# A change to a kernel

A Trainium2 kernel in raw Bass. Each change is traced through the code before it is run; then its result is given, and at the end why.

## The inputs

From the reference program:

~~~python
kernel_name = 'mk_xattn_seq_d1_seqx_r8_9db978'
~~~

The reference program's inputs, by name, type and shape:

~~~text
x: float32 [8, 56, 256]
ctx_2048: float32 [8, 1500, 256]
L0_xattn_ln1_scale: float32 [256]
L0_xattn_ln1_offset: float32 [256]
L0_xattn_wq1: float32 [256, 2048]
L0_xattn_bq1: float32 [2048]
L0_xattn_wk1: float32 [256, 2048]
L0_xattn_bk1: float32 [2048]
L0_xattn_wv1: float32 [256, 2048]
L0_xattn_bv1: float32 [2048]
L0_xattn_wo1: float32 [2048, 256]
L0_xattn_bo1: float32 [256]
L0_xattn_bias_k1: float32 [1, 1, 16, 128]
L0_xattn_bias_v1: float32 [1, 1, 16, 128]
L0_xattn_ln2_scale: float32 [256]
L0_xattn_ln2_offset: float32 [256]
L0_xattn_wq2: float32 [256, 2048]
L0_xattn_bq2: float32 [2048]
L0_xattn_wk2: float32 [256, 2048]
L0_xattn_bk2: float32 [2048]
L0_xattn_wv2: float32 [256, 2048]
L0_xattn_bv2: float32 [2048]
L0_xattn_wo2: float32 [2048, 256]
L0_xattn_bo2: float32 [256]
L0_xattn_bias_k2: float32 [1, 1, 16, 128]
L0_xattn_bias_v2: float32 [1, 1, 16, 128]
L0_xattn_ln_mlp_scale: float32 [256]
L0_xattn_ln_mlp_offset: float32 [256]
L0_xattn_w_fc1: float32 [256, 1024]
L0_xattn_b_fc1: float32 [1024]
L0_xattn_w_fc2: float32 [1024, 256]
L0_xattn_b_fc2: float32 [256]
~~~

## The kernel

This version passes the check below. Parts that the changes do not touch are left out, as marked.

~~~python
import concourse.bass as bass
from concourse import mybir
from contextlib import ExitStack
F32 = mybir.dt.float32
F32R = mybir.dt.float32r
ALU = mybir.AluOpType
ACT = mybir.ActivationFunctionType
X = mybir.AxisListType.X
ds = bass.ds
LAYERS, B, Q, D, H, K, T, F = 2, 8, 56, 256, 16, 128, 1500, 1024
P = 128
DC = D // P
ROWS = B * Q
RG = 4
RGP = ROWS // RG
FLAT = Q * H
TILES = FLAT // P
TQ = P // H
NT = B * TILES
# ... lines 20 to 25 left out
KEPT = (B - 1) * PIECES
BANK = 512
HALVES = 2
GT = (4, 3)
GROUPS = B * HALVES
STEPS = HALVES * NCT
LAYER_STEPS = B * STEPS
# ... lines 33 to 40 left out
QUARTER, QUARTERS = 32, 4
MOVES = QUARTERS * QUARTERS
TURNED = GROUPS - 1
# ... lines 44 to 50 left out
HI, LO = 0, 1
TERMS = ((HI, HI), (HI, LO), (LO, HI))
# ... lines 53 to 57 left out
INIT = 4
LN_CHAIN = 5
EXTRA = 80
LAST_HEAD = (H - 1) * TQ
# ... lines 62 to 64 left out
def build(nc, x_rows, ctx_nat, ctx_tr, weights, cols, out_bias, head_rows, value_rows,
          ident_in, mask_in, pick_in, dk_rows, lb_flat, out):
    stack = ExitStack()
    with stack:
# ... lines 69 to 76 left out
        def sem(name):
            return stack.enter_context(nc.semaphore(name))
        qt_at = place_at[0]
        qt = sb("qt", [P, NT, DC, P], F32)
# ... lines 81 to 87 left out
        rden = sb("rden", [P, NT], F32)
        pn_extra = sb("pn_extra", [P, NT], F32)
        mx_part = sb("mx_part", [P, BLOCKS, GT[0] * BLOCKS], F32)
        mx_all = sb("mx_all", [P, GT[0] * BLOCKS], F32)
        g_cols = sb("g_cols", [P, DC, H], F32)
        cq = sb("cq", [H, LAYERS], F32)
        dv = sb("dv", [EXTRA, LAYERS, K], F32)
        mask = sb("mask", [EXTRA, H], F32)
        pick = sb("pick", [P, TQ, EXTRA], F32)
# ... lines 97 to 105 left out
        p80 = sb("p80", [EXTRA, ROWS], F32R)
# ... lines 107 to 109 left out
        assert place_at[0] - at_turn == GT[0] * D * 4
# ... lines 111 to 114 left out
        slots = [sb("slots0", [XT, NCT, GT[0] * P], F32)]
        at_slots1 = place_at[0]
        slots.append(sb("slots1", [XT, NCT, GT[1] * P], F32))
        at_qs = place_at[0]
        qs = [sb("qs0", [P, 2, DC, GT[0] * P], F32R)]
        at_qs1 = place_at[0]
        qs.append(sb("qs1", [P, 2, DC, GT[1] * P], F32R))
        at_max = place_at[0]
        t_max = [sb(f"t_max{h}", [P, GT[h] * P], F32) for h in range(HALVES)]
        pt = sb("pt", [XT, 2, RING, GT[0] * P], F32R)
        on = sb("on", [P, GT[0], D + 2], F32)
# ... lines 126 to 137 left out
        dvm = [sb(f"dvm{u}", [EXTRA, K], F32R) for u in range(4)]
        dv80 = sb("dv80", [EXTRA, K], F32R)
# ... lines 140 to 144 left out
        oth = [sb(f"oth{s}", [P, 2, DC, ROWS], F32R) for s in range(2)]
# ... lines 146 to 154 left out
        turn = sb("turn", [P, GT[0], D], F32)
        place_at[0] = qt_at
        hrow = sb("hrow", [H, 3, LAYERS, K], F32)
        vrow = sb("vrow", [EXTRA, 2, LAYERS, K], F32)
        hdiff = sb("hdiff", [H, LAYERS, K], F32)
        hprod = sb("hprod", [H, LAYERS, K], F32)
        psum = stack.enter_context(nc.psum_tensor("psum", [P, 8 * BANK], F32))
        bank = [psum[:, i * BANK:(i + 1) * BANK] for i in range(8)]
        S_BANK = [bank[0], bank[1]]
        O_BANK = [bank[2 + j] for j in range(GT[0])]
        O_LAST = [bank[j] for j in range(GT[1])]
        NB_BANK, MT_BANK, OT_BANK = bank[6], bank[7], bank[7]
        OT_LAST = bank[1]
        PICK_BANK, LB_BANK, IDLE_BANK = bank[2], bank[4], bank[1]
        LN_BANK = [bank[7], bank[2]]
# ... lines 170 to 173 left out
        Y_BANK = [bank[3], bank[4], bank[6], bank[5]]
        zeroed, filled = sem("zeroed"), sem("filled")
        x_in = [sem(f"x_in{g}") for g in range(RG)]
        tables_in, consts_in, bo_in = sem("tables_in"), sem("consts_in"), sem("bo_in")
# ... lines 178 to 196 left out
        first_qs_hi, first_qs_lo = sem("first_qs_hi"), sem("first_qs_lo")
        most_qs_hi = sem("most_qs_hi")
        s_mm, copied, max_done = sem("s_mm"), sem("copied"), sem("max_done")
        mt_turned, mt_reduced, mt_gathered = sem("mt_turned"), sem("mt_reduced"), sem("mt_gathered")
        max_spread = sem("max_spread")
        shift_ready, rows_set = sem("shift_ready"), sem("rows_set")
        sub_done, exp_hi, exp_done = sem("sub_done"), sem("exp_hi"), sem("exp_done")
        pt_lo, pv_mm = sem("pt_lo"), sem("pv_mm")
        rden_ready, pn_ready = sem("rden_ready"), sem("pn_ready")
        on_act, on_dve = sem("on_act"), sem("on_dve")
        ot_mm, ot_out, ot_last = sem("ot_mm"), sem("ot_out"), sem("ot_last")
        turned, moved = sem("turned"), sem("moved")
# ... lines 209 to 214 stand in the diff
        out_written = sem("out_written")
        settled = sem("settled")
        N_TABLES, N_CONSTS = 2, 2
        def settle(eng):
            eng.sem_inc(settled, 1)
# ... lines 220 to 226 stand in the diff
                    oth_lo, c_lo, xb_ready],
            "pool": [zeroed, setup_step, nat_lo, tr_lo, w_lo, ln_pow, qs_hi, qs_lo, pt_lo, dv80_step, dvm_ready],
        }
        def start(eng, name):
            for counter in started_by[name]:
                eng.sem_inc(counter, INIT)
        qt_tiles = qt[:].rearrange("p n c r -> p c n r")
        def head_rows_of(h):
            return qt[:].rearrange("p n c (h e) -> p c n h e", h=H, e=TQ)[:, :, :, ds(h, 1)].rearrange(
                "p c n a e -> p c n (a e)")
        def of_tiles(ap):
            return ap.rearrange("p (n r) -> p n r", r=P)
        def by_tile(ap):
            return ap.rearrange("p c (n e) -> p c n e", e=TQ)
# ... lines 241 to 251 left out
        def as_f32(ap):
            return ap.bitcast(F32)
        def piece_views(p):
            nat = ctx[0:CT, ds(p * (PCT * NAT_W) + N_TR, PCT * NAT_W)].rearrange("p (t d) -> p t d", t=PCT)
            tr = ctx[:, 0:N_TR].rearrange("p (c h t) -> p c h t", c=DC, h=2)[:, :, :, ds(p * PT_COLS, PT_COLS)]
            return nat[:, :, 0:D], nat[:, :, D + 2:NAT_W], tr[:, :, HI], tr[:, :, LO]
# ... lines 258 to 261 left out
        def split_weights(h, part, c):
            return pt[0:keys_of(c), part, c % RING, 0:GT[h] * P]
        def scores(h, k, first=False):
            of_step = FIRST_BANKS[k % 4] if first and k < FIRST_WIDE else S_BANK[k % 2]
            return of_step[0:CT, 0:GT[h] * P]
        def shift(h, c):
            return NB_BANK[0:keys_of(c), 0:GT[h] * P]
        def most_heads(ap):
            return ap.rearrange("p (n r) -> p n r", r=P)[:, :, 0:LAST_HEAD]
        def last_head(ap):
            return ap.rearrange("p c (n r) -> p c n r", r=P)[:, :, :, LAST_HEAD:P]
        def lagging(k, lag):
            i = k - lag
            h, c = divmod(i % STEPS, NCT)
            return i, h, c
        def batch_at(l, b):
# ... lines 278 to 283 stand in the diff
            def load_weight(job, u, products):
                sp.wait_ge(w_lo, INIT + job - 3)
                settle(sp)
                if products is not None:
                    sp.wait_ge(gp_ready, INIT + products)
                    settle(sp)
                sp.dma_start(w_raw[u][:], weights[ds(job, 1)].rearrange("a p n -> (a p) n")).then_inc(w_in[u], 16)
            def load_bias(m):
                sp.wait_ge(xb_ready, INIT + m * RG)
                sp.dma_start(bo[:], out_bias[m:m + 1, :].rearrange("a n -> (a n)").partition_broadcast(RGP)).then_inc(
                    bo_in, 16)
            def load_dk_first(m):
                sp.wait_ge(gp_used, INIT + m * H)
# ... lines 297 to 302 left out
            def load_nat(batch, n, p):
                sp.wait_ge(nat_lo, INIT + n)
                settle(sp)
                sp.dma_start(nat_stage[:], ctx_nat[ds(batch, 1), ds(p, 1)].rearrange(
                    "a b t c d -> (a b t) c d")).then_inc(nat_in, 16)
            def load_tr(batch, n, p):
                sp.wait_ge(tr_lo, INIT + n)
                settle(sp)
# ... lines 311 to 326 left out
            for l in range(LAYERS):
                sp.wait_ge(c_mm, INIT + l * H)
                settle(sp)
# ... lines 330 to 345 left out
                def extra_row(b, h):
                    return lb_flat[l:l + 1, ds(batch_at(l, b) * FLAT + h * GT[0] * P, GT[h] * P)]
                def load_extra(b, h, first):
                    if not first:
                        sp.wait_ge(mt_turned, INIT + l * GROUPS + b * 2 + (h - 1))
                        settle(sp)
                    sp.dma_start(t_max[h][CT:XT, :], extra_row(b, h)).then_inc(max_row_in[h], 16)
                    if not first:
                        sp.wait_ge(pt_lo, INIT + l * LAYER_STEPS + b * STEPS + (h * NCT - STEPS + 1))
                        settle(sp)
                    sp.dma_start(slots[h][CT:XT, 0, :], extra_row(b, h)).then_inc(slot_row_in[h], 16)
                def move_context(b, h, quarters=range(QUARTERS)):
                    sp.wait_ge(turned, INIT + l * TURNED + b * 2 + (h + 1))
                    settle(sp)
                    for rows in quarters:
                        for dims in range(QUARTERS):
                            source = turn[rows * QUARTER:(rows + 1) * QUARTER, 0:GT[h]].rearrange(
                                "p j (c q r) -> p j c q r", c=DC, q=QUARTERS)[:, :, :, dims].rearrange(
                                "p j c r -> p (j c) r")
                            goal = qt[dims * QUARTER:(dims + 1) * QUARTER,
                                      ds(batch_at(l, b) * TILES + h * GT[0], GT[h])].rearrange(
                                "p n c (q r) -> p n c q r", q=QUARTERS)[:, :, :, rows].rearrange(
                                "p n c r -> p (n c) r")
                            sp.dma_start(goal, source).then_inc(moved, 16)
                def batch_loads(b, first, last):
# ... lines 371 to 373 left out
                    if not last:
                        load_tr(batch_at(l, b + 1), tr, 0)
                    if not first:
                        move_context(b - 1, 0, range(2))
                        load_nat(batch_at(l, b), nat + 1, 1)
                        move_context(b - 1, 0, range(2, QUARTERS))
                        load_nat(batch_at(l, b), nat + 2, 2)
                    if not last:
                        load_extra(b + 1, 0, False)
                    if not first:
                        load_nat(batch_at(l, b), nat + 3, 3)
                    if not last:
                        load_tr(batch_at(l, b + 1), tr + 1, 1)
                    if not first:
                        move_context(b - 1, 1, range(2))
                    if not last:
                        load_tr(batch_at(l, b + 1), tr + 2, 2)
                    if not first:
                        move_context(b - 1, 1, range(2, QUARTERS))
                    if not last:
                        load_nat(batch_at(l, b + 1), nat + PIECES, 0)
                        load_tr(batch_at(l, b + 1), tr + 3, 3)
                sp.wait_ge(lb_rows_ready, INIT + l + 1)
                sp.dma_start(lb_flat[l:l + 1, :].rearrange("a (n h e) -> (a h) n e", h=H, e=TQ),
                             lb_rows[:].rearrange("h (n e) -> h n e", e=TQ)).then_inc(lb_written, 16)
# ... lines 399 to 402 left out
                if l == 0:
                    sp.dma_start(mask[:], mask_in).then_inc(consts_in, 16)
                    sp.dma_start(pick[:], pick_in).then_inc(consts_in, 16)
                batch_loads(0, True, False)
                with sp.Fori(1, B - 1) as b:
                    batch_loads(b, False, False)
                batch_loads(B - 1, False, True)
                sp.wait_ge(pt_lo, INIT + l * LAYER_STEPS + (LAYER_STEPS - NCT))
                settle(sp)
                for u in range(4):
                    load_weight(l * JOBS + (H + u), u, l * H + (H - 3 + u))
                move_context(B - 1, 0)
                if l + 1 < LAYERS:
                    sp.wait_ge(moved, INIT + (l + 1) * (TURNED * MOVES * 16))
# ... lines 417 to 428 left out
        def _(pool):
            def weight_lo(job, u):
                pool.wait_ge(w_hi, INIT + job + 1)
                settle(pool)
                nc.gpsimd.tensor_tensor(w[u][:, LO, :], w_raw[u][:], as_f32(w[u][:, HI, :]),
                                        ALU.subtract).then_inc(w_lo, 1)
            def nat_part_lo(n, p):
# ... lines 436 to 438 left out
                settle(pool)
                nc.gpsimd.tensor_tensor(lo_part, nat_stage[:], as_f32(hi_part), ALU.subtract).then_inc(nat_lo, 1)
            def tr_part_lo(n, p):
                hi_part, lo_part = piece_views(p)[2:]
                pool.wait_ge(tr_hi, INIT + n + 1)
                settle(pool)
                nc.gpsimd.tensor_tensor(lo_part, tr_stage[:], as_f32(hi_part), ALU.subtract).then_inc(tr_lo, 1)
            def split_q(b, h, half, n):
                src = qt_tiles[:, half, ds(b * TILES + h * GT[0], GT[h])]
                nc.gpsimd.tensor_copy(of_tiles(qs[h][:, HI, half]), src).then_inc(qs_hi, 1)
                pool.wait_ge(qs_hi, INIT + n + 1)
                settle(pool)
                nc.gpsimd.tensor_tensor(of_tiles(qs[h][:, LO, half]), src, of_tiles(as_f32(qs[h][:, HI, half])),
                                        ALU.subtract).then_inc(qs_lo, 1)
            def norm(m):
                pool.wait_ge(ln_chain, INIT + m * LN_CHAIN + 1)
                settle(pool)
# ... lines 456 to 459 left out
            nat = as_f32(ctx[:, N_TR:N_TR + N_NAT]).rearrange("p (t d) -> p t d", t=NCT)
            pool.wait_ge(setup_step, INIT + 1)
            settle(pool)
            nc.gpsimd.memset(nat[96:P, 0, :], 0.0).then_inc(setup_step, 1)
            pool.wait_ge(setup_step, INIT + 2)
            settle(pool)
            nc.gpsimd.memset(nat[:, :, D:D + 2], 1.0).then_inc(setup_step, 1)
            pool.wait_ge(setup_step, INIT + 3)
            settle(pool)
            nc.gpsimd.memset(nat[0:CT, :, D + 1], 0.0).then_inc(setup_step, 1)
            pool.wait_ge(setup_step, INIT + 4)
            settle(pool)
# ... lines 472 to 479 left out
            for l in range(LAYERS):
# ... lines 481 to 490 left out
                def weights_lo(b, i, h, c):
                    pool.wait_ge(exp_done, INIT + l * LAYER_STEPS + b * STEPS + (i + 1))
                    settle(pool)
                    nc.gpsimd.tensor_tensor(split_weights(h, LO, c), logits(h, c),
                                            as_f32(split_weights(h, HI, c)), ALU.subtract).then_inc(pt_lo, 1)
                def batch_steps(b, first, last):
                    pieces = l * KEPT + b * PIECES
                    for k in range(STEPS):
# ... lines 499 to 501 left out
                        if k in SPLIT_SECOND:
                            half = SPLIT_SECOND.index(k)
                            if half == 0:
                                pool.wait_ge(s_mm, INIT + l * LAYER_STEPS + b * STEPS + 1)
                                settle(pool)
                            split_q(batch_at(l, b), 1, half, l * (2 * GROUPS - 2) + b * 4 + half)
# ... lines 508 to 510 left out
                        if k in TR_STEPS and not last:
# ... lines 512 to 516 left out
                        for half in range(DC):
                            if k == SPLIT_NEXT[0 if first else half] and not last:
                                if half == 0:
                                    pool.wait_ge(s_mm, INIT + l * LAYER_STEPS + b * STEPS + NCT)
                                    settle(pool)
                                split_q(batch_at(l, b + 1), 0, half, l * (2 * GROUPS - 2) + b * 4 + 2 + half)
                batch_steps(0, True, False)
                with pool.Fori(1, B - 1) as b:
                    batch_steps(b, False, False)
                batch_steps(B - 1, False, True)
                for k in range(SUB_LAG):
                    i, h, c = lagging(k, SUB_LAG)
                    weights_lo(B, i, h, c)
                pool.wait_ge(pt_lo, INIT + (l + 1) * LAYER_STEPS)
                settle(pool)
# ... lines 532 to 535 left out
                settle(pool)
                nc.gpsimd.tensor_tensor(dv80[32:64], dv_l[32:64], as_f32(dv80[32:64]),
                                        ALU.subtract).then_inc(dv80_step, 1)
                pool.wait_ge(dv80_step, INIT + l * 2 + 2)
                def mask_values(h, u):
                    nc.gpsimd.tensor_tensor(dvm[u][:], as_f32(dv80[:]), mask[:, ds(h, 1)].to_broadcast([EXTRA, K]),
                                            ALU.mult).then_inc(dvm_ready, 1)
                pool.wait_ge(consts_in, 16 * N_CONSTS)
# ... lines 544 to 547 left out
                pool.wait_ge(oth_lo, INIT + l * H + 2)
                for u in range(2, 4):
                    weight_lo(l * JOBS + (H + u), u)
                with pool.Fori(0, QUADS - 1) as quad:
                    for u in range(4):
                        weight_lo(l * JOBS + quad * 4 + (H + 4 + u), u)
                        pool.wait_ge(c_mm, INIT + l * H + quad * 4 + (u + 1))
                        settle(pool)
# ... lines 556 to 566 left out
        def _(pe):
            mm = nc.tensor.matmul
            def keep_busy(n):
                for _ in range(n):
                    mm(IDLE_BANK[:, 0:P], filler[:], filler[:], start=True, stop=True)
            def norm_transposes(m):
                for g in range(RG):
                    pe.wait_ge(xn_act if g % 2 else xn_dve, INIT + m * (RG // 2) + g // 2 + 1)
                    settle(pe)
                    for c in range(DC):
                        last = nc.tensor.transpose(LN_BANK[c][:, g * RGP:(g + 1) * RGP],
                                                   xn[:, g, c * P:(c + 1) * P], ident[0:RGP, 0:RGP])
                        if g == RG - 1:
                            last.then_inc(xt_mm, 1)
            def first_blocks(m, job, banks, done):
                def term(u, a, part, c):
                    return mm(banks[u][:, 0:ROWS], w[u][:, a, c * P:(c + 1) * P], ht[:, part, c, :],
                              start=(a, part, c) == (HI, HI, 0), stop=(part, c) == (LO, DC - 1))
                pe.wait_ge(w_hi, INIT + job + 2)
# ... lines 586 to 589 left out
                for u in range(2):
                    pe.wait_ge(w_lo, INIT + job + u + 1)
                    for c in range(DC):
                        term(u, LO, HI, c)
                for c in range(DC):
                    pe.wait_ge(h_lo, INIT + m * DC + c + 1)
                    for u in range(2):
                        last = term(u, HI, LO, c)
                        if c == DC - 1:
                            last.then_inc(done, 1)
            def residual(m):
                pe.wait_ge(xb_ready, INIT + m * RG + RG)
                for g in range(RG):
# ... lines 603 to 609 stand in the diff
                        counter, value = ready[m]
# ... lines 611 to 617 stand in the diff
                project(Q_BANK[u][:, 0:ROWS], u, job, lambda m, c: ht[:, m, c, :], None, False).then_inc(q_mm, 1)
            def carried_queries(u, n):
                bank_of = QP_BANK[u % 2]
                def term(a, m, c):
                    return mm(bank_of[c][:, 0:ROWS], w[u][:, a, D + c * P:D + (c + 1) * P], qh[u][:, m, :],
                              start=(a, m) == (HI, HI), stop=(a, m) == (HI, LO))
                pe.wait_ge(qp_out, INIT + 2 * (n - 1))
                pe.wait_ge(q_hi, INIT + n + 1)
                for c in range(DC):
                    for a in (HI, LO):
                        term(a, HI, c)
                pe.wait_ge(q_lo, INIT + n + 1)
                for c in range(DC):
                    term(HI, LO, c).then_inc(qp_mm if c == 0 else w_used, 1)
            def score_chunk(h, c, k, first, first_of=None):
                R = GT[h] * P
                terms = [(half, a, m) for half in range(DC) for a, m in TERMS]
                if first_of is not None:
                    terms = [(half, a, m) for m in (HI, LO) for half in range(DC) for a in (HI, LO)[:2 - m]]
                for half, a, m in terms:
                    if first_of is not None and (half, a) == (0, HI):
                        pe.wait_ge(first_qs_lo if m else first_qs_hi, INIT + first_of + 1)
                    last = mm(scores(h, k, first), ctx_tr_chunk(half, a, c), qs[h][:, m, half, 0:R],
                              start=(half, a, m) == terms[0], stop=(half, a, m) == terms[-1])
                last.then_inc(s_mm, 1)
            def context_of_high(h, c, j, out_bank):
                hi = split_weights(h, HI, c)[:, j * P:(j + 1) * P]
                mm(out_bank[:, 0:D + 2], hi, ctx_nat_hi(c), start=(c == 0), stop=False, skip_group_check=True)
                mm(out_bank[:, 0:D], hi, ctx_nat_lo(c), start=False, stop=False, skip_group_check=True)
            def context_of_low(h, c, j, out_bank):
                lo = split_weights(h, LO, c)[:, j * P:(j + 1) * P]
                return mm(out_bank[:, 0:D + 2], lo, ctx_nat_hi(c), start=False, stop=(c == NCT - 1),
                          skip_group_check=True)
            def context_transposes(j0, j1, out_bank):
                n = j1 - j0
                for half in range(DC):
                    for j in range(j0, j1):
                        at = (half * n + (j - j0)) * P
                        last = nc.tensor.transpose(out_bank[:, at:at + P], on[:, j, half * P:(half + 1) * P], ident[:])
                last.then_inc(ot_mm, 1)
            def head_context(u, n, job, extra):
                s = u % 2
                pe.wait_ge(c_lo, INIT + n - 3)
                if extra:
                    project(C_BANK[u][:, 0:ROWS], u, job, lambda m, c: oth[s][:, m, c, :],
                            ((oth_hi, INIT + n + 1), (oth_lo, INIT + n + 1)), True).then_inc(oth_used, 1)
                    pe.wait_ge(dvm_ready, INIT + n + 1)
# ... lines 665 to 675 stand in the diff
                    mm(C_BANK[u][:, 0:ROWS], dvm[u][:], p80[:], start=False, stop=True).then_inc(c_mm, 1)
            def row_group(u, g, first, last_head, terms=TERMS):
                rows = slice(g * RGP, (g + 1) * RGP)
                for a, m in terms:
                    last = mm(Y_BANK[g][0:RGP, 0:D], cs[u][:, a, rows], w[u][:, m, D:2 * D],
                              start=first and (a, m) == (HI, HI), stop=last_head and (a, m) == (LO, HI))
                return last
            def output_rows(u, n, first):
                pe.wait_ge(c_hi, INIT + n + 1)
                for g in range(RG):
                    row_group(u, g, first, False, TERMS[:2])
                pe.wait_ge(c_lo, INIT + n + 1)
                for g in range(RG):
                    last = row_group(u, g, False, False, TERMS[2:])
                last.then_inc(w_used, 1)
            def last_output_rows(n):
# ... lines 692 to 697 left out
                for g in range(2, RG):
                    row_group(2, g, False, False)
                    last = row_group(3, g, False, True)
                    if g == 2:
                        last.then_inc(y_mm, 1)
                last.then_inc(w_used, 2)
            def output_quad(n, job, extra, first, last_quad):
                for u in range(4):
                    if not (last_quad and u >= 2):
                        head_context((u + 2) % 4, n + (u + 2), job + (u + 2), extra)
# ... lines 708 to 716 left out
            for l in range(LAYERS):
                def extra_logits():
                    pe.wait_ge(gp_used, INIT + (l + 1) * H)
                    settle(pe)
                    pe.wait_ge(q_lo, INIT + (l + 1) * H)
                    for c in range(DC):
                        last = mm(LB_BANK[0:H, 0:ROWS], g_cols[:, c, :], ht32[:, c, :],
                                  start=(c == 0), stop=(c == DC - 1))
                    last.then_inc(lb_mm, 1)
# ... lines 726 to 738 left out
                def group_contexts(b, i, h, c, out_banks, tail_exp):
                    if h == 0 and c % PCT == 0:
                        pe.wait_ge(nat_lo, INIT + l * KEPT + b * PIECES + (i // STEPS) * PIECES + c // PCT + 1)
                    order = (3, 0, 1, 2) if h == 0 else range(GT[h])
                    if tail_exp is not None:
# ... lines 744 to 746 left out
                    for j in order:
                        if c == 0 and j == 3:
                            pe.wait_ge(on_dve, INIT + l * (3 * B) + b * 3 + (i // STEPS) * 3 - 1)
                        elif c == 0 and out_banks is O_LAST and j < 2:
                            pe.wait_ge(copied, INIT + (l + 1) * LAYER_STEPS)
                        elif c == 0 and out_banks is O_LAST:
                            pe.wait_ge(on_act, INIT + (l + 1) * (2 * GROUPS) - 3)
                        elif c == 0 and j in (0, 2):
                            pe.wait_ge(on_act, INIT + l * (2 * GROUPS) + b * 4 + (i // NCT) * 2 + j // 2 - 1)
                        elif c == 0 and j == 1:
                            pe.wait_ge(on_dve, INIT + l * (3 * B) + b * 3 + (i // STEPS) * 3 + h)
                        context_of_high(h, c, j, out_banks[j])
                        if tail_exp is None:
                            last = context_of_low(h, c, j, out_banks[j])
                    if tail_exp is not None:
                        pe.wait_ge(pt_lo, INIT + l * LAYER_STEPS + b * STEPS + (i + 1))
                        for j in order:
                            last = context_of_low(h, c, j, out_banks[j])
                    last.then_inc(pv_mm, 1)
                def batch_steps(b, first, tail):
                    for k in range(PV_LAG if tail else STEPS):
                        h, c = divmod(k, NCT)
                        before = (b - 1 if h == 0 else b, 1 - h)
                        group = l * GROUPS + b * 2 + h
                        if not tail:
# ... lines 772 to 774 left out
                            if c == 0 and not (first and h == 0):
                                pe.wait_ge(qs_lo, INIT + l * (2 * GROUPS - 2) + b * 4 + 2 * h)
# ... lines 777 to 780 left out
                            i, ph, pc = lagging(n + PV_LAG, PV_LAG)
                            if i >= 0 or not first:
                                group_contexts(b, i, ph, pc, O_LAST if tail and ph else O_BANK,
                                               k - (PV_LAG - SUB_LAG) if tail and k >= PV_LAG - SUB_LAG else None)
                batch_steps(0, True, False)
                with pe.Fori(1, B) as b:
                    batch_steps(b, False, False)
                batch_steps(B, False, True)
                pe.wait_ge(on_act, INIT + (l + 1) * (2 * GROUPS) - 2)
                pe.wait_ge(on_dve, INIT + (l + 1) * (3 * B) - 1)
                residual(l)
                pe.wait_ge(on_act, INIT + (l + 1) * (2 * GROUPS) - 1)
                pe.wait_ge(on_dve, INIT + (l + 1) * (3 * B))
# ... lines 794 to 808 stand in the diff
                output_quad(heads + 4 * (QUADS - 1), jobs + 4 * (QUADS - 1), True, False, True)
                keep_busy(15)
                norm_transposes(l + 1)
                keep_busy(4)
            pe.wait_ge(c_lo, INIT + LAYERS * H - 2)
            first_blocks(LAYERS, LAYERS * JOBS, C_BANK, c_mm)
            output_quad(LAYERS * H, LAYERS * JOBS, False, True, False)
            output_quad(LAYERS * H + 4, LAYERS * JOBS + 4, False, False, True)
        @block.scalar
        def _(act):
            go = nc.scalar.activation
            def weight_hi(job, u, n_raw):
                act.wait_ge(w_in[u], n_raw * 16 + 16)
                act.wait_ge(w_used, INIT + job - 3)
                go(w[u][:, HI, :], w_raw[u][:], ACT.Copy).then_inc(w_hi, 1)
            def norm_rows(m):
                act.wait_ge(ln_chain, INIT + m * LN_CHAIN + LN_CHAIN)
                for g in range(1, RG, 2):
                    go(xn[:, g, :], Y_BANK[g][0:RGP, 0:D] if m else xres[:, g, :], ACT.Identity,
                       bias=ln_b[:, g:g + 1], scale=ln_r[:, g:g + 1]).then_inc(xn_act, 1)
            def norm(m):
                at = m * (2 * DC) + COL_LN
                act.wait_ge(xt_mm, INIT + m * DC + DC)
                go(ht[:, HI, 0, :], LN_BANK[0][:, 0:ROWS], ACT.Identity, bias=col[:, ds(at + DC, 1)],
                   scale=col[:, ds(at, 1)]).then_inc(h_hi, 1)
                act.wait_ge(h32_ready, INIT + m * DC + 1)
                go(ht[:, HI, 1, :], ht32[:, 1, :], ACT.Copy).then_inc(h_hi, 1)
# ... lines 836 to 841 left out
            go(act_ready[:], filler[:, 0:1], ACT.Copy)
            for u in range(3):
                act.wait_ge(w_in[u], 16)
                go(w[u][:, HI, :], w_raw[u][:], ACT.Copy).then_inc(w_hi, 1)
# ... lines 846 to 849 left out
            for l in range(LAYERS):
                first_at = batch_at(l, 0) * TILES
                def query_hi(u, h):
                    act.wait_ge(q_mm, INIT + l * H + h + 1)
                    go(qh[u][:, HI, :], Q_BANK[u][:, 0:ROWS], ACT.Identity,
                       bias=col[:, ds(l * H + h + COL_BQ, 1)]).then_inc(q_hi, 1)
                def query_quad(quad, last_quad):
                    for u in range(4):
# ... lines 858 to 864 left out
                        if last_quad and u == 3:
                            act.wait_ge(qp_out, INIT + l * (2 * H) + 2 * (H - 1))
                            act.wait_ge(gp_used, INIT + (l + 1) * H)
                            for half in range(DC):
                                go(most_heads(qs[0][:, HI, half]), qt_tiles[:, half, first_at:first_at + GT[0], 0:LAST_HEAD],
                                   ACT.Copy).then_inc(most_qs_hi, 1)
                        act.wait_ge(qp_mm, INIT + l * H + h + 1)
                        for c in range(DC):
                            if c == 1:
                                act.wait_ge(w_used, INIT + l * JOBS + h + 1)
                            go(head_rows_of(h)[:, c], QP_BANK[u % 2][c][:, 0:ROWS].rearrange("p (n e) -> p n e", e=TQ),
                               ACT.Copy, scale=SCALE).then_inc(qp_out, 1)
# ... lines 877 to 881 left out
                go(last_head(qs[0][:, HI]), qt_tiles[:, :, first_at:first_at + GT[0], LAST_HEAD:P], ACT.Copy).then_inc(first_qs_hi, 1)
                def weights_hi(b, i, h, c, tail=False):
                    act.wait_ge(sub_done, INIT + l * LAYER_STEPS + b * STEPS + (i + 1))
                    act.wait_ge(pv_mm, INIT + l * LAYER_STEPS + b * STEPS + (i + 1 - RING))
                    rounded = go(split_weights(h, HI, c), logits(h, c), ACT.Exp)
                    if tail:
                        rounded.then_inc(exp_hi, 1)
                    go(logits(h, c), logits(h, c), ACT.Exp).then_inc(exp_done, 1)
                def normalized(b, h, out_banks):
                    act.wait_ge(rden_ready, INIT + l * GROUPS + b * 2 + (h + 1))
                    act.wait_ge(turned, INIT + l * TURNED + b * 2 + h)
                    for j in range(0, GT[h], 2):
                        go(on[:, j], out_banks[j][:, 0:D + 2], ACT.Copy,
                           scale=rden[:, ds(batch_at(l, b) * TILES + (h * GT[0] + j), 1)]).then_inc(on_act, 1)
                def copy_first(n):
# ... lines 897 to 899 left out
                    if n == NCT - 1:
                        act.wait_ge(max_done, INIT + l * GROUPS * (NCT - 1) + (NCT - 1))
                    else:
                        act.wait_ge(s_mm, INIT + l * LAYER_STEPS + (n + 1))
                    go(slot(h, c), scores(h, n, True), ACT.Copy).then_inc(copied, 1)
                def batch_steps(b, first, tail):
                    for k in range(PV_LAG if tail else STEPS):
                        h, c = divmod(k, NCT)
                        group = l * GROUPS + b * 2 + h
# ... lines 909 to 920 left out
                        if not first and not tail:
# ... lines 922 to 924 left out
                                act.wait_ge(max_done, INIT + group * (NCT - 1) + c)
                            go(slot(h, c), scores(h, k), ACT.Copy).then_inc(copied, 1)
                        if tail and k == 11:
                            weight_hi(l * JOBS + H, 0, l * 8 + 4)
                batch_steps(0, True, False)
                with act.Fori(1, B) as b:
                    batch_steps(b, False, False)
                batch_steps(B, False, True)
                act.wait_ge(moved, INIT + ((l + 1) * TURNED - 1) * (MOVES * 16))
                early, late = (slice(0, NT - TILES), slice(NT - TILES, NT)) if l == 0 else (slice(TILES, NT), slice(0, TILES))
                for s in range(2):
                    go(by_tile(oth[s][:, HI])[:, :, early], head_rows_of(s)[:, :, early],
                       ACT.Copy).then_inc(oth_early, 1)
# ... lines 938 to 953 stand in the diff
                def context_hi(h, s, free):
                    act.wait_ge(oth_used, INIT + free)
                    go(by_tile(oth[s][:, HI]), head_rows_of(h), ACT.Copy).then_inc(oth_hi, 1)
                def head_context(u, h):
                    act.wait_ge(c_mm, INIT + l * H + h + 1)
                    go(cs[u][:, HI, :], C_BANK[u][:, 0:ROWS], ACT.Identity,
                       bias=col[:, ds(l * H + h + COL_BV, 1)]).then_inc(c_hi, 1)
                for u in range(2):
                    context_hi(u + 2, u, l * H + (u + 1))
                    head_context(u, u)
                def output_quad(quad, first_quad, last_quad):
                    for u in range(4):
                        if first_quad and u == 0:
# ... lines 967 to 980 left out
                for g in range(RG):
                    go(xres[:, g, :], Y_BANK[g][0:RGP, 0:D], ACT.Copy).then_inc(saved, 1)
            def gelu(f):
# ... lines 984 to 986 left out
                go(g32[f % 2][:], C_BANK[f % 4][:, 0:ROWS], ACT.Gelu,
                   bias=col[:, COL_B1 + f:COL_B1 + f + 1]).then_inc(g32_ready, 1)
                act.wait_ge(g32_ready, INIT + f + 1)
                go(cs[f % 4][:, HI, :], g32[f % 2][:], ACT.Copy).then_inc(c_hi, 1)
# ... lines 991 to 995 left out
        def _(dve):
# ... lines 997 to 1004 left out
            def norm(m, while_waiting):
# ... lines 1006 to 1017 left out
                for g in range(0, RG, 2):
                    V.tensor_scalar(xn[:, g, :], rows_of(m, g), ln_mv[:, g, 0:1], ln_r[:, g:g + 1],
                                    ALU.subtract, ALU.mult).then_inc(xn_dve, 1)
# ... lines 1021 to 1030 left out
                for c in range(DC):
                    dve.wait_ge(h_hi, INIT + m * DC + c + 1)
                    V.tensor_tensor(ht[:, LO, c, :], ht32[:, c, :], as_f32(ht[:, HI, c, :]),
                                    ALU.subtract).then_inc(h_lo, 1)
# ... lines 1035 to 1047 left out
            def rows_complete(n, jobs, g):
                if g < RG - 1:
                    dve.wait_ge(y_mm, INIT + n * (RG - 1) + g + 1)
                else:
                    dve.wait_ge(w_used, INIT + jobs)
            def output_statistics(m, jobs):
                for g in range(RG):
                    rows_complete(m - 1, jobs, g)
# ... lines 1056 to 1073 left out
            def bias_differences():
                dve.wait_ge(hrow_in, 16)
                V.tensor_tensor(hdiff[:], hrow[:, 0], hrow[:, 1], ALU.subtract).then_inc(dk_ready, 1)
# ... lines 1077 to 1080 left out
            def value_difference():
                dve.wait_ge(vrow_in, 3 * 16)
                V.tensor_tensor(dv[:], vrow[:, 0], vrow[:, 1], ALU.subtract).then_inc(dv_ready, 1)
# ... lines 1084 to 1091 left out
            for l in range(LAYERS):
                first_at = batch_at(l, 0) * TILES
                def query_lo(u, h):
                    dve.wait_ge(q_hi, INIT + l * H + h + 1)
                    V.scalar_tensor_tensor(qh[u][:, LO, :], Q_BANK[u][:, 0:ROWS], col[:, ds(l * H + h + COL_BQ, 1)],
                                           as_f32(qh[u][:, HI, :]), ALU.add, ALU.subtract).then_inc(q_lo, 1)
# ... lines 1098 to 1120 left out
                for half in range(DC):
                    dve.wait_ge(most_qs_hi, INIT + l * DC + half + 1)
                    V.tensor_tensor(most_heads(qs[0][:, LO, half]), qt_tiles[:, half, first_at:first_at + GT[0], 0:LAST_HEAD],
                                    most_heads(as_f32(qs[0][:, HI, half])), ALU.subtract)
                dve.wait_ge(first_qs_hi, INIT + l + 1)
                V.tensor_tensor(last_head(qs[0][:, LO]), qt_tiles[:, :, first_at:first_at + GT[0], LAST_HEAD:P],
                                last_head(as_f32(qs[0][:, HI])), ALU.subtract).then_inc(first_qs_lo, 1)
# ... lines 1128 to 1134 left out
                def shifted(b, i, h, c):
                    if c == 0:
                        dve.wait_ge(copied, INIT + l * LAYER_STEPS + b * STEPS + (i + NCT))
                        dve.wait_ge(slot_row_in[h], (l * B + b) * 16 + (i // STEPS + 1) * 16)
                        dve.wait_ge(shift_ready, INIT + l * GROUPS + b * 2 + (i // NCT + 1))
                    V.tensor_tensor(logits(h, c), logits(h, c), shift(h, c), ALU.subtract).then_inc(sub_done, 1)
                def chunk_max(b, k, h, c, first):
                    done = (l * GROUPS + b * 2 + h) * (NCT - 1)
# ... lines 1143 to 1154 left out
                def turned_max(b, h):
                    group = l * GROUPS + b * 2 + h
                    n, R = GT[h] * BLOCKS, GT[h] * P
                    dve.wait_ge(max_done, INIT + (group + 1) * (NCT - 1))
                    dve.wait_ge(max_row_in[h], (l * B + b) * 16 + 16)
# ... lines 1160 to 1163 left out
                def gathered_max(b, h):
                    group = l * GROUPS + b * 2 + h
                    n = GT[h] * BLOCKS
# ... lines 1167 to 1170 left out
                def group_max(b, h):
                    group = l * GROUPS + b * 2 + h
                    n = GT[h] * BLOCKS
# ... lines 1174 to 1177 left out
                def spread_max(b, h):
                    group = l * GROUPS + b * 2 + h
                    n, R = GT[h] * BLOCKS, GT[h] * P
# ... lines 1181 to 1184 left out
                def normalized(b, h, out_banks):
                    group = l * GROUPS + b * 2 + h
                    at, n = tiles_of(batch_at(l, b), h), GT[h]
                    dve.wait_ge(pv_mm, INIT + (group + 1) * NCT)
                    first_bank = 0 if out_banks is O_LAST else 2
# ... lines 1190 to 1193 left out
                    for j in range(1, n, 2):
                        V.tensor_scalar(on[:, j], out_banks[j][:, 0:D + 2], rden[:, ds(batch_at(l, b) * TILES + (h * GT[0] + j), 1)],
                                        None, ALU.mult).then_inc(on_dve, 1)
                def extra_weights(b, h):
                    dve.wait_ge(on_act, INIT + l * (2 * GROUPS) + b * 4 + (2 * h + 2))
                    dve.wait_ge(on_dve, INIT + l * (3 * B) + b * 3 + (2 + h))
                    V.tensor_copy(pn_extra[:, tiles_of(batch_at(l, b), h)], on[:, 0:GT[h], D + 1]).then_inc(pn_ready, 1)
                def turn_context(b, h):
                    extra_weights(b, h)
                    dve.wait_ge(moved, INIT + (l * TURNED + b * 2 + h) * (MOVES * 16))
                    V.transpose(turn[:, 0:GT[h]], on[:, 0:GT[h], 0:D]).then_inc(turned, 1)
                def batch_steps(b, first, last, tail):
                    pieces = l * KEPT + b * PIECES
                    scored = INIT + l * LAYER_STEPS + b * STEPS
                    for k in range(PV_LAG if tail else STEPS):
# ... lines 1209 to 1232 left out
                        if k in TR_STEPS and not last:
# ... lines 1234 to 1240 left out
                batch_steps(0, True, False, False)
                with dve.Fori(1, B - 1) as b:
                    batch_steps(b, False, False, False)
                batch_steps(B - 1, False, True, False)
                batch_steps(B, False, True, True)
                early, late = (slice(0, NT - TILES), slice(NT - TILES, NT)) if l == 0 else (slice(TILES, NT), slice(0, TILES))
                def early_lo(s):
                    dve.wait_ge(oth_early, INIT + l * 2 + s + 1)
                    V.tensor_tensor(by_tile(oth[s][:, LO])[:, :, early], head_rows_of(s)[:, :, early],
                                    by_tile(as_f32(oth[s][:, HI]))[:, :, early], ALU.subtract)
                dve.wait_ge(consts_in, 16 * N_CONSTS)
                add_bias(l)
# ... lines 1253 to 1265 stand in the diff
                                    ALU.subtract).then_inc(oth_lo, 1)
                def head_context(u, h):
                    dve.wait_ge(c_hi, INIT + l * H + h + 1)
                    V.scalar_tensor_tensor(cs[u][:, LO, :], C_BANK[u][:, 0:ROWS], col[:, ds(l * H + h + COL_BV, 1)],
                                           as_f32(cs[u][:, HI, :]), ALU.add, ALU.subtract).then_inc(c_lo, 1)
                dve.wait_ge(p80_hi, INIT + l + 1)
                p80_l = p80[64:EXTRA].rearrange("p (t e) -> p t e", e=TQ)
                V.tensor_tensor(p80_l, PICK_BANK[64:EXTRA, 0:ROWS].rearrange("p (e t) -> p t e", e=TQ),
                                as_f32(p80_l), ALU.subtract).then_inc(p80_lo, 1)
                for u in range(2):
                    context_lo(u + 2, u)
                    head_context(u, u)
# ... lines 1278 to 1294 left out
            for f in range(FT):
                dve.wait_ge(c_hi, INIT + LAYERS * H + f + 1)
                V.tensor_tensor(cs[f % 4][:, LO, :], g32[f % 2][:], as_f32(cs[f % 4][:, HI, :]),
                                ALU.subtract).then_inc(c_lo, 1)
# ... lines 1299 to 1301 left out
def kernel(**inputs):
# ... lines 1303 to 1323 left out
    mask = np.zeros((EXTRA, H), np.float32)
    for g in range(3):
        mask[32 * g:32 * g + H] = np.eye(H, dtype=np.float32)
    pick = np.zeros((P, TQ, EXTRA), np.float32)
    for j in range(TQ):
        for g in range(3):
            pick[j::TQ, j, 32 * g:32 * g + H] = np.eye(H, dtype=np.float32)
    arrays = {
        "x_rows": a["x"].reshape(RG, RGP, D).transpose(1, 0, 2),
        "ctx_nat": ctx_in.reshape(B, PIECES, PCT, CT, D).transpose(0, 1, 3, 2, 4),
        "ctx_tr": ctx_in.reshape(B, PIECES, PT_COLS, DC, P).transpose(0, 1, 4, 3, 2),
# ... lines 1335 to 1341 left out
        "pick_in": pick,
# ... lines 1343 to 1348 left out
    lb_flat = nc.dram_tensor("lb_flat", (LAYERS, NT * P), F32, kind="Internal").ap()
    build(nc, **aps, dk_rows=dk_rows, lb_flat=lb_flat, out=out)
    got = run(nc, [arrays], core_ids=[0]).results[0]["out_rows"]
    return got.transpose(1, 0, 2).reshape(B, Q, D)
~~~

## The check

Each version is built for the chip and then run in the instruction-level simulator with its race detector on. The run must end, and the outputs must be finite and agree with the reference within bounds. A version can fail by a data race, a semaphore race, a deadlock, NaN or inf, wrong values, a read of memory that it has not written, or a refusal by the build. The simulator fills memory that was never written with NaN and refuses most reads of bytes that still belong to an earlier tile. The race detector takes semaphore waits and drains, with what follows from them, as order. Queue order serves between TensorE's matmuls and transposes, except in the row-tile case below; on another engine it does not order a compute instruction's write after an earlier compute instruction's read, whatever the distance. It also counts as data races, when nothing orders them, two engines on one PSUM bank and 32-partition quadrant, reads included; two matmuls from different row tiles of one tiling mode into one bank and quadrant; and two Pool instructions in which different Q7 cores both read or both write the same 16 partitions, the cores being counted from each operand's start partition. A wait on an engine's compute instruction covers its earlier compute instructions. Most reads of SBUF or PSUM bytes last written under another tensor's name are refused, padding included.

## Change 1, to the kernel above

~~~diff
--- before.py
+++ after.py
@@ -209,6 +209,7 @@
         pn_picked = sem("pn_picked")
         dv80_step, p80_hi, p80_lo = sem("dv80_step"), sem("p80_hi"), sem("p80_lo")
         dvm_ready, oth_early, oth_hi, oth_lo = sem("dvm_ready"), sem("oth_early"), sem("oth_hi"), sem("oth_lo")
+        oth_late = sem("oth_late")
         oth_used = sem("oth_used")
         c_mm, c_hi, c_lo, g32_ready = sem("c_mm"), sem("c_hi"), sem("c_lo"), sem("g32_ready")
         y_mm, xb_ready, saved, x_ready = sem("y_mm"), sem("xb_ready"), sem("saved"), sem("x_ready")
@@ -220,7 +221,7 @@
         started_by = {
             "pe": [w_used, xt_mm, q_mm, qp_mm, lb_mm, s_mm, pv_mm, ot_mm, pn_picked, oth_used, c_mm, y_mm],
             "act": [saved, xn_act, w_hi, h_hi, q_hi, qp_out, most_qs_hi, first_qs_hi, copied, exp_hi, exp_done, on_act, ot_out,
-                    p80_hi, oth_early, oth_hi, c_hi, g32_ready],
+                    p80_hi, oth_early, oth_late, oth_hi, c_hi, g32_ready],
             "dve": [filled, x_ready, ln_stats, ln_aggr, ln_chain, xn_dve, h32_ready, h_lo, dk_ready, cq_step, cq_ready,
                     dv_ready, gp_ready, gp_used, q_lo, first_qs_lo, lb_rows_ready, nat_hi, tr_hi, max_done,
                     mt_turned, mt_reduced, mt_gathered, max_spread, shift_ready, rows_set, sub_done, rden_ready, pn_ready, on_dve, ot_last, turned, moved, p80_lo,
@@ -278,6 +279,10 @@
             return b if l == 0 else b * -1 + (B - 1)
         def tiles_of(batch, h):
             return ds(batch * TILES + h * GT[0], GT[h])
+        def turned_heads(s):
+            return OT_BANK[:, 0:DC * 2 * P].rearrange("p (c n r) -> p c n r", c=DC, r=P)[:, :, :, s * TQ:(s + 1) * TQ]
+        def last_turned_heads(s):
+            return OT_LAST[:, 0:DC * P].rearrange("p (c r) -> p c r", c=DC)[:, :, s * TQ:(s + 1) * TQ]
         block = stack.enter_context(nc.Block())
         @block.sync
         def _(sp):
@@ -603,7 +608,8 @@
                     mm(Y_BANK[g][0:RGP, 0:D], ident[0:RGP, 0:RGP], xres[:, g, :], start=True, stop=False)
             def project(out_bank, u, job, moving, ready, more):
                 pe.wait_ge(w_hi, INIT + job + 1)
-                for a, m in TERMS:
+                order = TERMS if ready is None else (TERMS[0], TERMS[2], TERMS[1])
+                for a, m in order:
                     if (a, m) == (LO, HI):
                         pe.wait_ge(w_lo, INIT + job + 1)
                     elif ready is not None:
@@ -611,7 +617,7 @@
                         pe.wait_ge(counter, value)
                     for c in range(DC):
                         last = mm(out_bank, w[u][:, a, c * P:(c + 1) * P], moving(m, c),
-                                  start=(a, m, c) == (HI, HI, 0), stop=(not more and (a, m, c) == (LO, HI, DC - 1)))
+                                  start=(a, m, c) == (HI, HI, 0), stop=(not more and (a, m, c) == (*order[-1], DC - 1)))
                 return last
             def queries(u, n, job):
                 pe.wait_ge(q_lo, INIT + n - 3)
@@ -665,11 +671,13 @@
                     mm(C_BANK[u][:, 0:ROWS], dvm[u][:], p80[:], start=False, stop=True).then_inc(c_mm, 1)
                 else:
                     project(C_BANK[u][:, 0:ROWS], u, job, lambda m, c: ht[:, m, c, :], None, False).then_inc(c_mm, 1)
-            def first_contexts(n, job):
+            def first_contexts(n, job, picks):
                 for u in range(2):
                     pe.wait_ge(c_lo, INIT + n + u - 3)
                     project(C_BANK[u][:, 0:ROWS], u, job + u, lambda m, c, u=u: oth[u][:, m, c, :],
                             ((oth_hi, INIT + n + u + 1), (oth_lo, INIT + n + u + 1)), True).then_inc(oth_used, 1)
+                    if u == 0:
+                        picks()
                 pe.wait_ge(p80_lo, INIT + n // H + 1)
                 for u in range(2):
                     pe.wait_ge(dvm_ready, INIT + n + u + 1)
@@ -794,15 +802,16 @@
                 context_transposes(0, 2, OT_BANK)
                 pe.wait_ge(on_act, INIT + (l + 1) * (2 * GROUPS))
                 context_transposes(2, GT[1], OT_LAST)
-                pe.wait_ge(consts_in, 16 * N_CONSTS)
-                pe.wait_ge(pn_ready, INIT + (l + 1) * GROUPS)
-                settle(pe)
-                for j in range(TQ):
-                    last = mm(PICK_BANK[0:EXTRA, j * NT:(j + 1) * NT], pick[:, j, :], pn_extra[:],
-                              start=(j == 0), stop=True, skip_group_check=True)
-                last.then_inc(pn_picked, 1)
+                def picks():
+                    pe.wait_ge(consts_in, 16 * N_CONSTS)
+                    pe.wait_ge(pn_ready, INIT + (l + 1) * GROUPS)
+                    settle(pe)
+                    for j in range(TQ):
+                        last = mm(PICK_BANK[0:EXTRA, j * NT:(j + 1) * NT], pick[:, j, :], pn_extra[:],
+                                  start=(j == 0), stop=True, skip_group_check=True)
+                    last.then_inc(pn_picked, 1)
                 heads, jobs = l * H, l * JOBS + H
-                first_contexts(heads, jobs)
+                first_contexts(heads, jobs, picks)
                 output_quad(heads, jobs, True, True, False)
                 with pe.Fori(1, QUADS - 1) as quad:
                     output_quad(heads + quad * 4, jobs + quad * 4, True, False, False)
@@ -938,16 +947,23 @@
                 for u in range(1, 4):
                     weight_hi(l * JOBS + (H + u), u, l * 8 + 4)
                 normalized(B - 1, 1, O_LAST)
+                act.wait_ge(moved, INIT + (l + 1) * (TURNED * MOVES * 16))
+                turned_at = late.start + GT[0]
+                for s in range(2):
+                    go(by_tile(oth[s][:, HI])[:, :, late.start:turned_at], head_rows_of(s)[:, :, late.start:turned_at],
+                       ACT.Copy).then_inc(oth_late, 1)
                 act.wait_ge(ot_mm, INIT + l * 2 + 1)
+                for s in range(2):
+                    go(by_tile(oth[s][:, HI])[:, :, turned_at:turned_at + 2], turned_heads(s), ACT.Copy)
+                    if s == 0:
+                        act.wait_ge(ot_mm, INIT + l * 2 + 2)
+                    go(by_tile(oth[s][:, HI])[:, :, late.stop - 1], last_turned_heads(s), ACT.Copy).then_inc(oth_hi, 1)
+                act.wait_ge(oth_lo, INIT + l * H + 2)
                 last_at = (batch_at(l, B - 1) + 1) * TILES
                 go(qt_tiles[:, :, last_at - GT[1]:last_at - 1],
                    OT_BANK[:, 0:DC * 2 * P].rearrange("p (c n r) -> p c n r", c=DC, r=P), ACT.Copy).then_inc(ot_out, 1)
                 act.wait_ge(ot_out, INIT + l + 1)
                 act.wait_ge(ot_last, INIT + l + 1)
-                act.wait_ge(moved, INIT + (l + 1) * (TURNED * MOVES * 16))
-                for s in range(2):
-                    go(by_tile(oth[s][:, HI])[:, :, late], head_rows_of(s)[:, :, late],
-                       ACT.Copy).then_inc(oth_hi, 1)
                 act.wait_ge(pn_picked, INIT + l + 1)
                 go(p80[:].rearrange("p (t e) -> p t e", e=TQ), PICK_BANK[0:EXTRA, 0:ROWS].rearrange(
                     "p (e t) -> p t e", e=TQ), ACT.Copy).then_inc(p80_hi, 1)
@@ -1253,13 +1269,19 @@
                 for s in range(2):
                     early_lo(s)
                 normalized(B - 1, 1, O_LAST)
+                turned_at = late.start + GT[0]
+                for s in range(2):
+                    dve.wait_ge(oth_late, INIT + l * 2 + s + 1)
+                    V.tensor_tensor(by_tile(oth[s][:, LO])[:, :, late.start:turned_at], head_rows_of(s)[:, :, late.start:turned_at],
+                                    by_tile(as_f32(oth[s][:, HI]))[:, :, late.start:turned_at], ALU.subtract)
+                dve.wait_ge(oth_hi, INIT + l * H + 2)
+                for s in range(2):
+                    V.tensor_tensor(by_tile(oth[s][:, LO])[:, :, turned_at:turned_at + 2], turned_heads(s),
+                                    by_tile(as_f32(oth[s][:, HI]))[:, :, turned_at:turned_at + 2], ALU.subtract)
+                    V.tensor_tensor(by_tile(oth[s][:, LO])[:, :, late.stop - 1], last_turned_heads(s),
+                                    by_tile(as_f32(oth[s][:, HI]))[:, :, late.stop - 1], ALU.subtract).then_inc(oth_lo, 1)
+                V.tensor_copy(qt[:, (batch_at(l, B - 1) + 1) * TILES - 1], OT_LAST[:, 0:DC * P].rearrange("p (c r) -> p c r", c=DC)).then_inc(ot_last, 1)
                 extra_weights(B - 1, 1)
-                dve.wait_ge(ot_mm, INIT + (l + 1) * 2)
-                V.tensor_copy(qt[:, (batch_at(l, B - 1) + 1) * TILES - 1], OT_LAST[:, 0:DC * P].rearrange("p (c r) -> p c r", c=DC)).then_inc(ot_last, 1)
-                for s in range(2):
-                    dve.wait_ge(oth_hi, INIT + l * H + s + 1)
-                    V.tensor_tensor(by_tile(oth[s][:, LO])[:, :, late], head_rows_of(s)[:, :, late],
-                                    by_tile(as_f32(oth[s][:, HI]))[:, :, late], ALU.subtract).then_inc(oth_lo, 1)
                 def context_lo(h, s):
                     dve.wait_ge(oth_hi, INIT + l * H + h + 1)
                     V.tensor_tensor(by_tile(oth[s][:, LO]), head_rows_of(h), by_tile(as_f32(oth[s][:, HI])),
~~~

### Trace

1. The diff in order.
- New semaphore `oth_late`, added to the "act" start list.
- Helpers `turned_heads(s)` (OT_BANK, bank 7) and `last_turned_heads(s)` (OT_LAST, bank 1).
- `project` takes the order (HI,HI), (LO,HI), (HI,LO) when `ready` is given, and the stop term follows the order.
- `first_contexts` calls `picks()` after u == 0. The PICK_BANK (bank 2) matmuls move there from before the call.
- ACT: the `moved` wait comes earlier. Late tiles split into four from qt (`oth_late`) and three straight from PSUM (`oth_hi`). The qt copy now follows a wait on `oth_lo`.
- DVE: the same split for the LO half. The `ot_last` copy and `extra_weights` follow it.

2. Semaphore values. `start` gives `oth_late` INIT = 4. ACT adds 1 for each s, so layer 0 reaches 5 and 6, and layer 1 reaches 7 and 8. DVE waits `INIT + l * 2 + s + 1` = 5, 6, then 7, 8. `oth_hi` and `oth_lo` still gain one per s: the first PSUM copy carries no increment, the second carries `.then_inc(oth_hi, 1)`. Each is raised by one engine only, so no other increment can satisfy these waits.

3. Indices. TILES = 56*16/128 = 7 and NT = 56. Layer 0: late = 49:56, `turned_at` = 53, so the pieces are 49..52, 53..54 and 55. Layer 1: late = 0:7, with pieces 0..3, 4..5 and 6, since `batch_at(1, 7)` = 0. `move_context(B - 1, 0)` fills exactly the first four. `early` is the complement in both layers, so every oth column is written.

4. PSUM layout. `context_transposes(0, 2, OT_BANK)` puts (half, j) at (half*2 + j)*128, which is "p (c n r)" with c = 2, n = 2. `context_transposes(2, 3, OT_LAST)` uses half*128, which is "p (c r)". Head s lies at r = s*8..s*8+7, the same columns that `head_rows_of(s)` takes from qt after a plain copy. Shapes are [128, 2, 2, 8] and [128, 2, 8] on both sides. The values therefore match the old route.

5. Operand legality. ACT reads PSUM fp32 and writes SBUF. Each DVE subtract that reads PSUM has one PSUM tensor and one SBUF tensor; the Trainium skill's PSUM page allows at most one tensor input from PSUM. Pool touches no PSUM.

6. Does PSUM data exist when ACT reads it? The s = 0 read of OT_BANK follows `ot_mm` l*2+1. OT_LAST follows l*2+2. DVE waits for `oth_hi` l*H+2, which comes after both. Meanwhile PE writes bank 1 while ACT reads bank 7, so no shared bank.

7. Do ACT and DVE meet in a bank? DVE starts its PSUM reads only after the second `oth_hi`, ACT's last PSUM read of that group. ACT reads OT_BANK again only after `act.wait_ge(oth_lo, INIT + l * H + 2)`. DVE's remaining copy then reads bank 1 while ACT reads bank 7. Apart.

8. Can PE overwrite a bank still being read? `project` for u = 0 starts on `oth_hi` l*H+1, when ACT and DVE still need banks 7 and 1. The C_BANK line is left out. Y_BANK holds 3, 4, 6, 5 with `residual` already open. In the passing code picks in bank 2 had to survive both projects, so C_BANK[0] and C_BANK[1] come from 0, 1 and 7. The natural order is 0, then 1. With bank 0 for u = 0, its last readers are the `normalized` ones, covered by the `on_act` and `on_dve` waits before the transposes.

9. The u = 1 project, taken as bank 1. Between the two projects PE runs `pe.wait_ge(pn_ready, INIT + (l + 1) * GROUPS)`. The last `pn_ready` comes from `extra_weights(B - 1, 1)`, which DVE issues after both LO subtracts and after the `ot_last` copy. A wait on an engine's compute instruction covers its earlier compute instructions, so every DVE read of bank 1 is over; ACT's are before `oth_hi`. That closes bank 1. Were C_BANK[1] bank 7, ACT's `ot_out` copy would be unordered with it; the printed lines do not show that assignment.

10. Later C banks. `head_context` for u = 2 and 3 comes after `p80_lo`. ACT raises `p80_hi` after waiting for `ot_out`, `ot_last` and `pn_picked`, and DVE raises `p80_lo` after that. Banks 7 and 2 are then free.

11. Picks in bank 2. O_LAST[2] was last read by ACT under `on_act`, awaited before. The `start=True` at j == 0 clears only bank 2's bits; the Trainium skill's PSUM page confines a clear to the bank written. The open group of u = 0 in another bank keeps its sums.

12. Is there a cycle? PE in u = 0 waits for `oth_hi` 1, `w_lo` and `oth_lo` 1. DVE's `oth_lo` needs `oth_hi` 2, which needs `moved` and `ot_mm` 2. PE issued both transposes already. SP's `moved` needs `turned` 15 of the layer, from the DVE tail. ACT then waits for `oth_lo` 2, `ot_last` and `pn_picked`. DVE supplies the first two with no wait on picks. PE supplies the third after `pn_ready`. Pool's printed wait on `oth_lo` l*H+2 precedes weights 2 and 3 only; lines 544 to 547 are out, but PE needed w_lo for u = 0 before that count was useful to it in the old order too. No cycle appears.

13. New project order. For (LO, HI) it waits `w_lo`, and `oth_hi` was already awaited in the first term. (HI, LO) waits `oth_lo`. Start stays on (HI, HI, 0). With `ready` None the order is TERMS and stop is still (LO, HI, 1). Only summation order changes.

14. qt hazards. ACT writes tiles 53..54 and DVE writes 55. Reads by the new code touch 49..52 and the early tiles, so they are disjoint. Head 2 onward reads all tiles: ACT after `ot_out` and `ot_last`, DVE after an `oth_hi` raised behind them. The four moved tiles are read after the full `moved`; DVE inherits that through `oth_late`.

15. Is the earlier oth write safe if oth shares space? Early columns of the same rows were already written before this point, interleaved with the late ones. A shared `turn` is covered by the full `moved` wait, so only an odd overlay would matter.

16. `extra_weights` is later now. `on` is rewritten next layer only after a later `rden_ready` from DVE, so its read is ordered.

17. The riskiest new access is the u = 1 project into its C bank while the turned banks are being drained. `pn_ready`, raised after the `ot_last` copy, closes it for bank 1. The left-out C_BANK line is the remaining doubt. The forecast is a pass.

Verdict before the run: it passes the check (chance of passing: 84 in 100).

### Result

The version passed the check. It also gave the right result on a Trainium2 chip.

## Why change 1 passed

A near version failed with a data race:

~~~text
PsumBankConflict: PSUM bank conflict (core 0): DVE READ(psum) and the earlier Activation READ(psum) both use PSUM bank 7, partitions 0-31, and nothing orders them: the earlier instruction is Activation instruction #695 and engine DVE is only synchronized with Activation instructions through #694.
Prior Instruction I-7030 : ACT Activation out=[dt.float32r@oth1_113_set+424:[[1792, 128], [448, 2], [1, 16]]] in=[dt.float32@psum_set+3592:[[4096, 128], [128, 4], [1, 8]], 0, 1, 0] func=ActivationFunctionType.Copy 
[cut]
~~~

From that version to this one:

~~~diff
--- before.py
+++ after.py
@@ -1275,6 +1275,6 @@
                     V.tensor_tensor(by_tile(oth[s][:, LO])[:, :, late.start:turned_at], head_rows_of(s)[:, :, late.start:turned_at],
                                     by_tile(as_f32(oth[s][:, HI]))[:, :, late.start:turned_at], ALU.subtract)
+                dve.wait_ge(oth_hi, INIT + l * H + 2)
                 for s in range(2):
-                    dve.wait_ge(oth_hi, INIT + l * H + s + 1)
                     V.tensor_tensor(by_tile(oth[s][:, LO])[:, :, turned_at:turned_at + 2], turned_heads(s),
                                     by_tile(as_f32(oth[s][:, HI]))[:, :, turned_at:turned_at + 2], ALU.subtract)
~~~

The easiest place to break is bank 7, `OT_BANK`. ACT and DVE now both read the turned heads straight from PSUM, ACT for the HI part and DVE for the LO part. The deciding rule comes from the check and the message: two engines on one PSUM bank and quadrant need an order, reads included. The Trainium skill's PSUM page says the same for the chip, ScalarE read with VectorE read among the measured collisions.

`dve.wait_ge(oth_hi, INIT + l * H + 2)` keeps it right. The second `oth_hi` is raised by ACT's s = 1 `last_turned_heads` copy, and a wait on it covers all four of its HI copies from banks 7 and 1. ACT's later copy of `OT_BANK` is held by `act.wait_ge(oth_lo, INIT + l * H + 2)`, so it follows DVE's reads.

The near version waited `INIT + l * H + s + 1`. At s = 0 this released DVE after the first `oth_hi`, while ACT could still read `turned_heads(1)`. The message names that read: output in `oth1`, `psum` offset 3592 = 7 * 512 + 8, instruction #695, with DVE synchronized only through #694, the s = 0 copy that raises `oth_hi`. The DVE instruction is not named; likely it is the s = 0 `turned_heads` subtract.

The trace in hindsight. The forecast was right. Step 7 decided it: DVE's PSUM reads start after the second `oth_hi`, and ACT returns to bank 7 only after the second `oth_lo`. Step 9 closed the other new risk, with `pn_ready` standing between the two projects and coming after the `ot_last` copy. 

Steps 8 and 9 rested on the left-out C_BANK line: bank 0 for u = 0 and bank 1 for u = 1 were inferred. The simulator pass excludes a conflict there, so it settles the doubt about bank 7 for u = 1 for the check, though it does not print the assignment. Step 12 also left Pool's unseen lines open; the run ended, so no deadlock lay there.

To carry over. When two engines take turns reading PSUM tiles that share one bank, check that the second engine waits for the first engine's last read of that bank, not for the increment of its own slice, and that the first engine waits again before it returns to the bank.
